# Splitting the combine-weight broadcast by token chunk and issuing the first expert pair's up-projection ahead of the last weight transposes

A Trainium2 kernel in raw Bass, reviewed for correctness before it was run.

## The reference

~~~python
import numpy as np
import jax
import jax.numpy as jnp
def _softmax(x, axis=-1):
    return jax.nn.softmax(x, axis=axis)
def _gelu(x):
    return jax.nn.gelu(x, approximate=True)
def _silu(x):
    return jax.nn.silu(x)
def _sigmoid(x):
    return jax.nn.sigmoid(x)
def _layernorm(x, axis=-1, eps=1e-05):
    m = jnp.mean(x, axis=axis, keepdims=True)
    v = jnp.var(x, axis=axis, keepdims=True)
    return (x - m) / jnp.sqrt(v + eps)
def _scatter_add(tgt, idx, src, axis=0):
    return tgt.at[idx].add(src)
def _segment_sum(src, seg, n):
    return jax.ops.segment_sum(src, seg, n)
kernel_name = 'mk_flamingo_gated_d1_seqx_r8_8afc83'
def setup_inputs(seed: int=0):
    np.random.seed(seed)
    _w = jnp.asarray
    def _rec_inputs():
        import jax
        import jax.numpy as jnp
        _rk = jax.random.key(seed)
        x = -0.0002928 + 1 * jax.random.normal(jax.random.fold_in(_rk, 1), (32, 56, 128), jnp.float32)
        _lenS = 56 - jax.random.randint(jax.random.fold_in(_rk, 7), (32,), 0, max(1, 56 // 4) + 1, jnp.int32)
        _lenS2 = 1500 - jax.random.randint(jax.random.fold_in(_rk, 8), (32,), 0, max(1, 1500 // 4) + 1, jnp.int32)
        _ctx_1024P = jax.random.normal(jax.random.fold_in(_rk, 11), (32, 16, 128), jnp.float32)
        _ctx_1024c = jax.random.dirichlet(jax.random.fold_in(_rk, 511), 0.3 * jnp.ones((16,), jnp.float32), (32, 1500))
        _ctx_1024t = jnp.einsum('bsk,bkd->bsd', _ctx_1024c, _ctx_1024P)
        _ctx_1024t = _ctx_1024t * jax.lax.rsqrt(jnp.mean(jnp.square(_ctx_1024t)) + 1e-12) * 0.953939
        ctx_1024 = -0.000191848 + 0.999787 * (_ctx_1024t + 0.3 * jax.random.normal(jax.random.fold_in(_rk, 611), (32, 1500, 128), jnp.float32))
        _g = jax.random.normal(jax.random.fold_in(_rk, 9001), (2, 1), jnp.float32)
        _g = jnp.sign(_g) * jnp.maximum(jnp.abs(_g), 1.0) + (_g == 0) * 1.0
        g_xattn = _g[0]
        g_ffn = _g[1]
        return (x, ctx_1024, g_xattn, g_ffn)
    x, ctx_1024, g_xattn, g_ffn = _rec_inputs()
    def _L0_xattn_setup():
        import jax, jax.numpy as jnp
        import numpy as np
        D_MODEL = 128
        NUM_HEADS = 16
        DEPTH = D_MODEL // NUM_HEADS
        key = jax.random.key(seed)
        ks = jax.random.split(key, 10)
        B, T, C = (2, 256, 384)
        s = 1.0 / np.sqrt(D_MODEL)
        inp = {'x': jax.random.normal(ks[0], (B, T, D_MODEL), dtype=jnp.float32), 'context': jax.random.normal(ks[1], (B, C, D_MODEL), dtype=jnp.float32), 'Wq': jax.random.normal(ks[2], (D_MODEL, D_MODEL), dtype=jnp.float32) * s, 'bq': jnp.zeros((D_MODEL,), dtype=jnp.float32), 'Wk': jax.random.normal(ks[3], (D_MODEL, D_MODEL), dtype=jnp.float32) * s, 'bk': jnp.zeros((D_MODEL,), dtype=jnp.float32), 'Wv': jax.random.normal(ks[4], (D_MODEL, D_MODEL), dtype=jnp.float32) * s, 'bv': jnp.zeros((D_MODEL,), dtype=jnp.float32), 'Wo': jax.random.normal(ks[5], (D_MODEL, D_MODEL), dtype=jnp.float32) * s, 'bo': jnp.zeros((D_MODEL,), dtype=jnp.float32)}
        return inp
    _L0_xattn_all = _L0_xattn_setup()
    _L0_xattn_in = {k: v for k, v in _L0_xattn_all.items() if k in ('Wq', 'bq', 'Wk', 'bk', 'Wv', 'bv', 'Wo', 'bo')}
    del _L0_xattn_all
    def _L0_ffn_setup():
        import jax, jax.numpy as jnp
        import numpy as np
        NUM_EXPERTS = 160
        TOP_K = 8
        ROUTED_SCALE = 2.5
        HIDDEN = 128
        INTER = 64
        key = jax.random.key(seed)
        ks = jax.random.split(key, 7)
        B, S = (1, 256)
        return {'hidden_states': jax.random.normal(ks[0], (B, S, HIDDEN), dtype=jnp.float32), 'router_w': jax.random.normal(ks[1], (NUM_EXPERTS, HIDDEN), dtype=jnp.float32) * 0.02, 'expert_bias': jnp.zeros((NUM_EXPERTS,), dtype=jnp.float32), 'w_gate': jax.random.normal(ks[2], (NUM_EXPERTS, INTER, HIDDEN), dtype=jnp.float32) * 0.02, 'w_down': jax.random.normal(ks[3], (NUM_EXPERTS, HIDDEN, INTER), dtype=jnp.float32) * 0.02, 'w_gate_shared': jax.random.normal(ks[4], (INTER, HIDDEN), dtype=jnp.float32) * 0.02, 'w_down_shared': jax.random.normal(ks[5], (HIDDEN, INTER), dtype=jnp.float32) * 0.02}
    _L0_ffn_all = _L0_ffn_setup()
    _L0_ffn_in = {k: v for k, v in _L0_ffn_all.items() if k in ('router_w', 'expert_bias', 'w_gate', 'w_down', 'w_gate_shared', 'w_down_shared')}
    del _L0_ffn_all
    return {'x': x, 'ctx_1024': ctx_1024, 'g_xattn': g_xattn, 'g_ffn': g_ffn, 'L0_xattn_Wq': _L0_xattn_in['Wq'], 'L0_xattn_bq': _L0_xattn_in['bq'], 'L0_xattn_Wk': _L0_xattn_in['Wk'], 'L0_xattn_bk': _L0_xattn_in['bk'], 'L0_xattn_Wv': _L0_xattn_in['Wv'], 'L0_xattn_bv': _L0_xattn_in['bv'], 'L0_xattn_Wo': _L0_xattn_in['Wo'], 'L0_xattn_bo': _L0_xattn_in['bo'], 'L0_ffn_router_w': _L0_ffn_in['router_w'], 'L0_ffn_expert_bias': _L0_ffn_in['expert_bias'], 'L0_ffn_w_gate': _L0_ffn_in['w_gate'], 'L0_ffn_w_down': _L0_ffn_in['w_down'], 'L0_ffn_w_gate_shared': _L0_ffn_in['w_gate_shared'], 'L0_ffn_w_down_shared': _L0_ffn_in['w_down_shared']}
def reference(x, ctx_1024, g_xattn, g_ffn, L0_xattn_Wq, L0_xattn_bq, L0_xattn_Wk, L0_xattn_bk, L0_xattn_Wv, L0_xattn_bv, L0_xattn_Wo, L0_xattn_bo, L0_ffn_router_w, L0_ffn_expert_bias, L0_ffn_w_gate, L0_ffn_w_down, L0_ffn_w_gate_shared, L0_ffn_w_down_shared):
    import jax
    import jax.numpy as jnp
    def _L0_xattn_ref(x, context, Wq, bq, Wk, bk, Wv, bv, Wo, bo):
        import jax, jax.numpy as jnp
        import numpy as np
        D_MODEL = 128
        NUM_HEADS = 16
        DEPTH = D_MODEL // NUM_HEADS
        B, T, D = x.shape
        C = context.shape[1]
        H, d = (NUM_HEADS, DEPTH)
        q = x @ Wq.T + bq
        k = context @ Wk.T + bk
        v = context @ Wv.T + bv
        q = q.reshape(B, T, H, d).transpose(0, 2, 1, 3)
        k = k.reshape(B, C, H, d).transpose(0, 2, 1, 3)
        v = v.reshape(B, C, H, d).transpose(0, 2, 1, 3)
        scores = jnp.einsum('bhtd,bhcd->bhtc', q, k) / jnp.sqrt(jnp.asarray(d, x.dtype))
        attn = jax.nn.softmax(scores, axis=-1)
        out = jnp.einsum('bhtc,bhcd->bhtd', attn, v)
        out = out.transpose(0, 2, 1, 3).reshape(B, T, D)
        return out @ Wo.T + bo
    def _L0_ffn_ref(hidden_states, router_w, expert_bias, w_gate, w_down, w_gate_shared, w_down_shared):
        import jax, jax.numpy as jnp
        import numpy as np
        NUM_EXPERTS = 160
        TOP_K = 8
        ROUTED_SCALE = 2.5
        HIDDEN = 128
        INTER = 64
        B, S, H = hidden_states.shape
        x = hidden_states.reshape(-1, H)
        T = x.shape[0]
        logits = x @ router_w.T + expert_bias[None, :]
        probs = jax.nn.sigmoid(logits)
        top_w, top_idx = jax.lax.top_k(probs, TOP_K)
        top_w = top_w / (jnp.sum(top_w, axis=-1, keepdims=True) + 1e-09)
        top_w = top_w * ROUTED_SCALE
        combine = jnp.zeros((T, NUM_EXPERTS), dtype=x.dtype)
        combine = combine.at[jnp.arange(T)[:, None], top_idx].set(top_w)
        h1 = jax.nn.silu(jnp.einsum('th,eih->eti', x, w_gate))
        h1w = h1 * combine.T[:, :, None]
        routed = jnp.einsum('eti,ehi->th', h1w, w_down)
        shared = jax.nn.silu(x @ w_gate_shared.T) @ w_down_shared.T
        return (routed + shared).reshape(B, S, H)
    x = x + jnp.tanh(g_xattn[0]) * _L0_xattn_ref(_layernorm(x, axis=-1), ctx_1024, L0_xattn_Wq, L0_xattn_bq, L0_xattn_Wk, L0_xattn_bk, L0_xattn_Wv, L0_xattn_bv, L0_xattn_Wo, L0_xattn_bo)
    x = x + jnp.tanh(g_ffn[0]) * _L0_ffn_ref(_layernorm(x, axis=-1), L0_ffn_router_w, L0_ffn_expert_bias, L0_ffn_w_gate, L0_ffn_w_down, L0_ffn_w_gate_shared, L0_ffn_w_down_shared)
    return x
_drawn_inputs = setup_inputs
def setup_inputs(seed=0):
    import zlib
    import numpy as np
    out = dict(_drawn_inputs(seed))
    spreads = {'L0_xattn_bq': (0.0, 0.445),
     'L0_xattn_bk': (0.0, 0.8),
     'L0_xattn_bv': (0.0, 0.1),
     'L0_xattn_bo': (0.0, 0.1),
     'L0_ffn_expert_bias': (0.0, 0.666)}
    factors = {'L0_ffn_router_w': 4.207,
     'L0_ffn_w_gate': 4.031,
     'L0_ffn_w_down': 4.01,
     'L0_ffn_w_gate_shared': 3.574,
     'L0_ffn_w_down_shared': 3.493}
    for name, (base, spread) in spreads.items():
        noise = np.random.default_rng([zlib.crc32(name.encode()), seed]).standard_normal(out[name].shape)
        drawn = base * np.exp(spread * noise) if base else spread * noise
        out[name] = jnp.asarray(drawn.astype(out[name].dtype))
    for name, factor in factors.items():
        out[name] = (out[name] * factor).astype(out[name].dtype)
    return out
~~~

## The kernel before

This version passed the check below.

Parts that the change does not touch are left out, as marked.

~~~python
import concourse.bass as bass
from concourse import mybir
from contextlib import ExitStack
def flamingo_gated_block(nc, x, ctx, g_xattn, g_ffn, Wq, bq, Wk, bk, Wv, bv, Wo, bo,
                         router_w, expert_bias, w_gate, w_down, w_gate_shared, w_down_shared, out):
    fp32 = mybir.dt.float32
    fp16 = mybir.dt.float16
    bf16 = mybir.dt.bfloat16
    ALU = mybir.AluOpType
    ACT = mybir.ActivationFunctionType
    AX = mybir.AxisListType
    B, T, D = x.shape
    C = ctx.shape[1]
    H = 16
    d = D // H
    E, I, _ = w_gate.shape
    TOP_K = 8
    ROUTED_SCALE = 2.5
    EPS_LN = 1e-5
    EPS_TOPK = 1e-9
    QSCALE = float(d) ** -0.5
    N = B * T
    PT = 2 * T
    NP = B // 2
    HT = H * T
    KT = 12
    KP = C // KT
    NCH = 3
    CK = C // NCH
    TPC = KT // NCH
    MT = HT // 128
    HG = 4
    GC = HT // HG
    VG = 8
    VC = 3 * T
    OC = 4 * T
    PR = 3
    NTC = 4
    TC = N // NTC
    PPC = NP // NTC
    EP = E // 2
    WPP = EP // (B // 2)
    WR = 4
    LAG = 3
    PREP_AT = {0: [(1, 0), (3, 1), (6, 2)], 1: [(1, 3), (6, 4)]}
    DEN_AT, SPREAD_AT, OUT_AT, NEG_AT = 5, 8, 10, KT - 1
    SM_REST = 21
    EARLY, LATE = (0, 12), (12, NP)
    FIRST, REST = (0, PPC), (PPC, NP)
    CENTRE_REST_AT, VAR_REST_AT, SCALE_REST_AT, TOKENS_REST_AT, Q_REST_AT = (0, 3), (0, 4), (0, 5), (0, 7), (0, 9)
    CONSTANT_AT, BANK_FREE_AT = (1, 11), (2, 1)
    CENTRE_AT, VAR_AT, SCALE_AT = (B, 0), (B, 2), (B, 3)
    TOKENS_AT = {(B, 5): 0, (B, 9): 1, (B + 1, 0): 2}
    LOGITS_AT = {(B + 1, 1): (0, 1), (B + 1, 2): (2, 3)}
    PROB_AT, TOP_AT, COMB_AT = (B + 1, 3), (B + 1, 4), (B + 1, 8)
    COMBT_AT = {(B + 1, 9): 0, (B + 1, 10): 1, (B + 1, 11): 2}
    stk = ExitStack()
    with stk:
        def sb(name, shape, dt=fp32):
            return stk.enter_context(nc.sbuf_tensor(name, shape, dt))
        def sem(name):
            return stk.enter_context(nc.semaphore(name))
# ... lines 63 to 117 left out
        c_scratch = nc.dram_tensor("c_scratch", [EP, 2, N], fp32, kind="Internal").ap()
        w_scratch = nc.dram_tensor("w_scratch", [EP, 128, 4, 128], fp16, kind="Internal").ap()
# ... lines 120 to 143 left out
        bank = [stk.enter_context(nc.psum_tensor(f"bank{i}", [128, 512], fp32)) for i in range(8)]
        ST = [bank[0], bank[1]]
        SM = [bank[2], bank[3]]
        OB = bank[4]
        PJ = [bank[5], bank[6]]
        EB = bank[7]
        SH = bank[4]
        YB = [bank[0], bank[1], bank[2], bank[3]]
        ZB = [bank[4], bank[5], bank[6], bank[7]]
        TOKB = [PJ[1], PJ[1], PJ[1], bank[2]]
        LGB = [bank[2], bank[3], bank[5], bank[6], bank[3], bank[0]]
        CTB = [bank[2], bank[3], bank[5], bank[6], bank[2], bank[3], bank[1], bank[2]]
# ... lines 156 to 162 left out
        S = {name: sem(name) for name in names}
# ... lines 164 to 178 left out
        IDENT, MASKS, V_ONES, K_ONES = 2, 11, 12, 13
        NSMALL = 4
        QROWS = 2 * 16 * 3 * HG
# ... lines 182 to 201 left out
        def aside(step, k, *stages):
            for at, stage in stages:
                if isinstance(step[0], int) and (num(step), k) == at:
                    stage()
        def chunks_at(k, place):
            i = 2 * k + place
            return [] if i == SM_REST or i > MT * NCH else [i - (i > SM_REST)]
        def tile_at(step, k, late):
            j = k - LAG - late
            return (j, back(step, 2), on(step, 2)) if j >= 0 else (j + KT, back(step, 3), on(step, 3))
        def pj(step, kind, c):
            return PJ[(step[1] + 3 * c + "TKV".index(kind)) % 2]
# ... lines 214 to 221 left out
        def _(sp):
# ... lines 223 to 226 left out
            load_x(*FIRST, x_in)
            for n, w in enumerate((Wq, Wk, Wv, Wo)):
                sp.dma_start(w_raw[:, n, :], w).then_inc(weights_in, 16)
            for dst, src in ((bqc, bq), (bkc, bk), (bvc, bv)):
                sp.dma_start(dst[:, :], src.rearrange("(p a) -> p a", a=1)).then_inc(bias_in, 16)
            sp.dma_start(ctx_in[:, 0, :, :], ctx[0].rearrange("(p j) c -> p j c", j=KT)).then_inc(ctx_here[0], 16)
            load_x(*REST, x_rest)
            sp.dma_start(bo_b[:, :], row(bo).to_broadcast([PT, D])).then_inc(small_in, 16)
            sp.dma_start(eb_b[:, :], row(expert_bias).to_broadcast([PT, E])).then_inc(small_in, 16)
            for n, g in enumerate((g_xattn, g_ffn)):
                sp.dma_start(g_raw[:, n:n + 1], row(g).to_broadcast([PT, 1])).then_inc(small_in, 16)
            sp.dma_start(ctx_in[:, 1, :, :], ctx[1].rearrange("(p j) c -> p j c", j=KT)).then_inc(ctx_here[1], 16)
            sp.dma_start(sh_raw[0:I, 0, :], w_gate_shared).then_inc(late_in, 16)
            sp.dma_start(sh_raw[:, 1, 0:I], w_down_shared).then_inc(late_in, 16)
            sp.dma_start(r_raw[:, :, :], router_w.rearrange("(a p) h -> p a h", a=2)).then_inc(late_in, 16)
            def stack_queries(c0, c1):
                sp.wait_ge(q_hi_done, c1)
                sp.wait_ge(q_lo_done, c1)
                cols = slice(c0 * TC, c1 * TC)
                for g in range(HG):
                    for r, part in enumerate((q_hi, q_lo, q_hi)):
                        sp.dma_start(q_stk[32 * r:32 * r + 32, g, cols], part[32 * g:32 * g + 32, cols])\
                          .then_inc(q_rows, 16)
# ... lines 250 to 252 left out
            for h in range(H):
                g, c = (h // 3, h % 3) if h < 12 else (h - 12, 3)
                p0 = 32 * g + (d * c if c < 3 else 0)
                sp.dma_start(wo_m[p0:p0 + d, c, :], woT[d * h:d * h + d, :]).then_inc(wo_rows, 16)
            stack_queries(1, NTC)
            def body(step):
                if on(step, 1):
                    h, u = back(step, 1)
                    b = num((h, u))
                    read, made = (b - 1) * (2 * KT), b * NCH + NCH
                    if not isinstance(h, int):
                        read, made = sp.to_reg(read), sp.to_reg(made)
                    until(sp, st_done, read)
                    sp.wait_ge(k_lo_done, made)
                    for g in range(HG):
                        for r, part in enumerate((0, 0, 1)):
                            sp.dma_start(k_stk[32 * r:32 * r + 32, u, g, :], kparts[32 * g:32 * g + 32, u, part, :])\
                              .then_inc(kst_here[u], 16)
                if on(step, -1) and not (isinstance(step[0], int) and num(step) < 1):
                    h, u = back(step, -1)
                    b = num((h, u))
                    sp.wait_ge(t_done, (b - 1) * NCH)
                    sp.dma_start(ctx_in[:, u, :, :], ctx[bass.ds(b, 1)].rearrange("a (p j) c -> p (a j) c", j=KT))\
                      .then_inc(ctx_here[u], 16)
                if on(step, 1):
                    u = back(step, 1)[1]
                    b = num(back(step, 1))
                    sp.wait_ge(qst_made, b + 1)
                    sp.wait_ge(neg_copied, b + 1)
                    sp.dma_start(q_st[96:97, u, :, :, :].rearrange("p a b c -> p (a b c)"), neg_row[:, :])\
                      .then_inc(row_here[u], 16)
            attention(sp, body, B - 2)
            for i in range(WPP):
                sp.wait_ge(w_stored[i], 16 * (B // 2))
            for n in range(WR):
                sp.dma_start(w_ring[:, n, :, :], w_scratch[n]).then_inc(ring_here[n], 16)
            for c in range(NTC):
                sp.wait_ge(cb_cp, 2 * c + 2)
                sp.dma_start(c_scratch[:, :, c * TC:(c + 1) * TC], combT[0:EP, :, c * TC:(c + 1) * TC])\
                  .then_inc(c_stored, 16)
            sp.wait_ge(c_stored, 16 * NTC)
            def weights_of(n, q):
                for a in range(2):
                    src = c_scratch[n:n + 1, a, :] if isinstance(n, int) else \
                        c_scratch[bass.ds(n, 1)].rearrange("o a t -> o (a t)")[:, a * N:(a + 1) * N]
                    sp.dma_start(c_ring[q][a * I:(a + 1) * I, :], src.to_broadcast([I, N])).then_inc(c_here[q], 16)
            for n in range(WR):
                weights_of(n, n)
            with sp.Fori(1, EP // WR) as i:
                for q in range(WR):
                    used = sp.to_reg(i * (WR * NTC) + (q - WR + 2) * NTC)
                    weighed = sp.to_reg(i * (WR * NTC) + (q - WR + 1) * NTC)
                    sp.wait_ge(dn_done, used)
                    sp.dma_start(w_ring[:, q, :, :], w_scratch[bass.ds(i * WR + q, 1)].rearrange("a p b c -> p (a b) c"))\
                      .then_inc(ring_here[q], 16)
                    sp.wait_ge(h_done, weighed)
                    weights_of(i * WR + q, q)
            for c in range(NTC):
                sp.wait_ge(fin_done, c + 1)
                for b in range(2):
                    sp.dma_start(out.rearrange("(n b) t c -> b t n c", b=2)[b, :, c * PPC:(c + 1) * PPC, :],
                                 xc[b * T:(b + 1) * T, c * PPC:(c + 1) * PPC, :]).then_inc(stored, 16)
            sp.wait_ge(stored, 16 * 2 * NTC)
        @block.gpsimd
        def _(pool):
            made = [0]
            def const(ins):
                made[0] += 1
                ins.then_inc(consts, 1)
                pool.wait_ge(consts, made[0])
            const(pool.memset(ident[:, :], 0.0))
            const(pool.affine_select(out=ident[:, :], in_=ident[:, :], compare_op=ALU.not_equal, fill=1.0,
                                     base=0, pattern=[[-1, 128]], channel_multiplier=1))
            assert made[0] == IDENT
            def load_pair(step):
                for _, i in PREP_AT[step[1]]:
                    h = step[0]
                    until(pool, w_tr, h * WPP + (i + 1 - WPP))
                    pool.dma_start(w_in[:, i, 0, :], gate_pairs[bass.ds(h * WPP + i, 1)].rearrange("a p c -> p (a c)"))\
                        .then_inc(w_here[i], 16)
                    pool.dma_start(w_in[:, i, 1, :].rearrange("p (e c) -> p e c", e=2),
# ... lines 334 to 362 left out
            def add_constant():
                pool.wait_ge(constant_made, 1)
                pool.wait_ge(ln_sub, 2)
                pool.tensor_tensor(xt[:, :, :], xt[:, :, :], bo_b[:, :].unsqueeze(1).to_broadcast([PT, NP, D]),
                                   ALU.add).then_inc(pre_done, 1)
            pool.wait_ge(q_hi_done, 1)
            def body(step):
                if on(step, 0):
# ... lines 371 to 373 left out
                    pool.tensor_tensor(q_blk[:, u, :, :],
                                       q_hi[:, bass.ds(b * T, T)].unsqueeze(1).to_broadcast([D, H, T]),
                                       head_mask[:, :].unsqueeze(2).to_broadcast([D, H, T]), ALU.mult)\
                        .then_inc(qblk_made, 1)
                if on(step, 1):
# ... lines 379 to 381 left out
                if on(step, 1):
                    h, u = back(step, 1)
                    b = num((h, u))
                    until(pool, st_done, (b - 1) * (2 * KT))
                    for g in range(HG):
                        last = pool.tensor_tensor(q_st[0:96, u, g, :, :],
                                                  q_stk[0:96, g, bass.ds(b * T, T)].unsqueeze(1).to_broadcast([96, HG, T]),
                                                  stack_mask[:, :].unsqueeze(2).to_broadcast([96, HG, T]), ALU.mult)
                    last.then_inc(qst_made, 1)
            attention(pool, body, B - 2, {1: ones, 2: add_constant})
        @block.scalar
        def _(act):
# ... lines 394 to 396 left out
            def root(n, p0, p1):
                act.wait_ge(ln_var, n)
                act.activation(stat[:, 3, p0:p1], stat[:, 2, p0:p1], ACT.Sqrt).then_inc(ln_root, 1)
            def query_tokens(c0, c1):
                for c in range(c0, c1):
                    act.wait_ge(xn_tr, c + 1)
                    act.activation(xnT[:, c * TC:(c + 1) * TC], bank[c][:, 0:TC], ACT.Copy).then_inc(xn_cp, 1)
            def queries(c0, c1):
                for c in range(c0, c1):
                    act.wait_ge(q_mm, c + 1)
# ... lines 407 to 427 left out
            def body(step):
                for k in range(KT):
                    j, bt, there = tile_at(step, k, 0)
                    for f in range(2):
                        if there:
                            b = num(bt)
                            act.wait_ge(st_done, b * (2 * KT) + (2 * j + f + 1))
                            if f == 0:
                                until(act, pv_done, b * KT + (j - PR + 1))
# ... lines 437 to 447 left out
            def tokens(c):
                act.wait_ge(xn_tr, NTC + c + 1)
                if c == 0:
                    act.wait_ge(qblk_made, B)
                act.activation(q_hi[:, c * TC:(c + 1) * TC], TOKB[c][:, 0:TC], ACT.Copy).then_inc(xh_cp, 1)
            def sigmoid(n, p0, p1):
                act.wait_ge(lg_biased, (p1 + 2) // 3)
                act.activation(prob[:, p0:p1, :], prob[:, p0:p1, :], ACT.Sigmoid).then_inc(prob_done, 1)
            def weights_out(c):
                if c == 0:
                    act.wait_ge(qst_made, B)
                for a in range(2):
                    act.wait_ge(cb_tr, 2 * c + a + 1)
                    act.activation(combT[0:EP, a, c * TC:(c + 1) * TC], CTB[2 * c + a][0:EP, 0:TC],
                                   ACT.Copy).then_inc(cb_cp, 1)
            def values(bt, bank_v, c):
                u = bt[1]
# ... lines 465 to 474 left out
            def evacuate(step, k):
# ... lines 476 to 479 left out
                if k < 0 and on(step, 2):
                    b = num(back(step, 2))
                    act.wait_ge(neg_tr, b + 1)
                    if not (isinstance(b, int) and b == 0):
                        hp, up = back(step, 3)
                        act.wait_ge(row_here[up], hp * 16 + 16)
                    act.activation(neg_row[:, :], EB[0:MT, 0:64].bitcast(fp16), ACT.Copy).then_inc(neg_copied, 1)
                if on(step, 3) and k - 1 == DEN_AT:
# ... lines 488 to 521 left out
            for t in range(NTC):
                act.wait_ge(z_done, t + 1)
                act.activation(h_f[0:I, t, :], ZB[t][0:I, 0:TC], ACT.Silu).then_inc(s_done, 1)
                act.wait_ge(s_done, t + 1)
                act.activation(h_hi[0:I, t, :], h_f[0:I, t, :], ACT.Copy).then_inc(hh_done, 1)
            weights_out(NTC - 1)
            def silu(n, t, first=False):
                m = n * NTC + (NTC + t)
                act.wait_ge(z_done, m + 1)
                if not (first and t < 2):
                    act.wait_ge(h_done, m - (NTC + 1))
                act.activation(s_act[:, t % 2, :], ZB[t][:, 0:TC], ACT.Silu).then_inc(s_done, 1)
            def hi_part(n, t):
                act.wait_ge(h_done, n * NTC + (t + 1))
                act.activation(h_hi[:, t, :], h_f[:, t, :], ACT.Copy).then_inc(hh_done, 1)
            def pairs(base, first=False):
                for q in range(WR):
                    for t in range(NTC):
# ... lines 540 to 549 left out
            for c in range(NTC):
                act.wait_ge(dn_done, EP * NTC + NTC)
                act.activation(xnT[:, c * TC:(c + 1) * TC], YB[c][:, 0:TC], ACT.Copy).then_inc(y_cp, 1)
        @block.vector
        def _(dve):
# ... lines 555 to 573 left out
            def scale(n, p0, p1):
                dve.wait_ge(ln_root, n)
                link(v.reciprocal(stat[:, 4, p0:p1], stat[:, 3, p0:p1]))
                v.tensor_tensor(xc[:, p0:p1, :], xc[:, p0:p1, :],
                                stat[:, 4, p0:p1].unsqueeze(2).to_broadcast([PT, p1 - p0, D]),
                                ALU.mult).then_inc(ln_done, 1)
            def queries(c0, c1):
                for c in range(c0, c1):
                    dve.wait_ge(q_hi_done, c + 1)
# ... lines 583 to 618 left out
            def body(step):
                for k in range(KT):
# ... lines 621 to 623 left out
                    if on(step, 3) and k == LAG:
                        b = num(back(step, 3))
                        dve.wait_ge(pv_done, b * KT + KT)
                        until(dve, nrm_done, b)
                        v.tensor_copy(o_raw[:, :], OB[:, 0:OC]).then_inc(o_copied, 1)
# ... lines 629 to 644 left out
            def tokens(c):
                if c == 0:
                    dve.wait_ge(q_rows, QROWS)
                dve.wait_ge(xh_cp, c + 1)
                cols = slice(c * TC, (c + 1) * TC)
                v.tensor_copy(xnT[:, cols], TOKB[c][:, 0:TC]).then_inc(xf_cp, 1)
                v.tensor_tensor(q_lo[:, cols], TOKB[c][:, 0:TC], q_hi[:, cols], ALU.subtract).then_inc(xl_cp, 1)
            def biased(groups):
                for q in groups:
# ... lines 654 to 658 left out
                    v.tensor_tensor(prob[:, 3 * q:3 * q + n, :],
                                    LGB[q][0:PT, 0:n * E].rearrange("p (n e) -> p n e", e=E),
                                    eb_b[:, :].unsqueeze(1).to_broadcast([PT, n, E]), ALU.add).then_inc(lg_biased, 1)
            def largest(g, p0, p1):
                dve.wait_ge(prob_done, g)
# ... lines 664 to 668 left out
            def router_weights(p0, p1):
# ... lines 670 to 675 left out
                v.tensor_tensor(comb[:, p0:p1, :], comb[:, p0:p1, :],
                                wsum[:, 2, p0:p1].unsqueeze(2).to_broadcast([PT, p1 - p0, E]), ALU.mult)\
                    .then_inc(comb_done, 1)
            def evacuate(step, k):
                c = k // TPC
                if on(step, 3) and k == OUT_AT and back(step, 3)[1] == 1:
                    h = back(step, 3)[0]
                    dve.wait_ge(op_done, h + 1)
                    if isinstance(h, int) and h == 0:
                        dve.wait_ge(pre_done, 1)
                    v.scalar_tensor_tensor(out=xt[:, bass.ds(h, 1), :], in0=EB[0:PT, 0:D].unsqueeze(1),
                                           scalar=tg[:, 0:1], in1=xt[:, bass.ds(h, 1), :],
                                           op0=ALU.mult, op1=ALU.add).then_inc(x2_done, 1)
                if k >= 0 and on(step, 0):
                    h, u = step
                    b = num(step)
# ... lines 692 to 698 left out
                                               in0=pj(step, "K", c)[:, 0:CK], scalar=bkc[:, 0:1],
                                               in1=kparts[:, u, 0, c * CK:(c + 1) * CK],
                                               op0=ALU.add, op1=ALU.subtract).then_inc(k_lo_done, 1)
                    for at, i in PREP_AT[u]:
                        if at == k:
                            dve.wait_ge(w_hi_done, h * WPP + (i + 1))
                            v.tensor_tensor(w_out[:, i, 1:4:2, :], EB[:, 0:256].rearrange("p (a b) -> p a b", a=2),
                                            w_out[:, i, 0:4:2, :], ALU.subtract).then_inc(w_lo_done, 1)
                if on(step, 3) and k == DEN_AT:
                    b = num(back(step, 3))
                    dve.wait_ge(den_done, b + 1)
                    until(dve, wide_done, b)
                    v.reciprocal(rec[:, :, :], EB[0:PT, 0:8].rearrange("p (a s) -> p a s", a=2)).then_inc(rec_done, 1)
                if on(step, 3) and k == SPREAD_AT:
                    h, u = back(step, 3)
                    b = num((h, u))
                    dve.wait_ge(spread_done, b + 1)
                    if u == 0:
                        until(dve, op_done, h)
                    v.tensor_tensor(o_nrm[:, :, u, :], EB[:, 0:OC].rearrange("p (n t) -> p n t", t=T),
                                    o_raw[:, :].rearrange("p (n t) -> p n t", t=T), ALU.mult).then_inc(nrm_done, 1)
            attention(dve, body)
            dve.wait_ge(x2_done, NP)
            centre(*LATE)
            variance(4, sq_late, *LATE)
            scale(4, *LATE)
            tokens(NTC - 1)
            biased((4, 5))
            largest(2, *LATE)
            router_weights(*LATE)
            for t in range(NTC):
                dve.wait_ge(hh_done, t + 1)
                v.tensor_tensor(h_lo[0:I, t, :], h_f[0:I, t, :], h_hi[0:I, t, :], ALU.subtract).then_inc(hl_done, 1)
            def weigh(i, q, t):
                n = i * WR + q
                m = n * NTC + (NTC + t)
                dve.wait_ge(s_done, m + 1)
                if t == 0:
                    dve.wait_ge(c_here[q], i * 32 + 32)
                dve.wait_ge(hh_done, m - (NTC - 1))
                v.tensor_tensor(h_f[:, t, :], c_ring[q][:, t * TC:(t + 1) * TC], s_act[:, t % 2, :], ALU.mult).then_inc(h_done, 1)
            def lo_part(n, t):
                dve.wait_ge(hh_done, n * NTC + (NTC + t + 1))
                v.tensor_tensor(h_lo[:, t, :], h_f[:, t, :], h_hi[:, t, :], ALU.subtract).then_inc(hl_done, 1)
            def pairs(i, first=False):
                base = i * WR
                for q in range(WR):
                    for t in range(NTC):
                        weigh(i, q, t)
                        if t:
                            lo_part(base + q, t - 1)
                        elif not (first and q == 0):
                            lo_part(base + (q - 1), NTC - 1)
            pairs(0, True)
            with dve.Fori(1, EP // WR) as i:
                pairs(i)
            lo_part(EP - 1, NTC - 1)
            for c in range(NTC):
                dve.wait_ge(y_tr, c + 1)
                v.scalar_tensor_tensor(out=xc[:, c * PPC:(c + 1) * PPC, :],
                                       in0=bank[4 + c][0:PT, :].rearrange("p (n c) -> p n c", c=D),
                                       scalar=tg[:, 1:2], in1=xt[:, c * PPC:(c + 1) * PPC, :],
                                       op0=ALU.mult, op1=ALU.add).then_inc(fin_done, 1)
        @block.tensor
        def _(pe):
            pe.wait_ge(consts, IDENT)
            pe.wait_ge(weights_in, 16 * 4)
            for n in range(4):
                pe.transpose(bank[n][:, 0:D], w_raw[:, n, :], ident[:, :]).then_inc(wp_tr, 1)
            def transpose_tokens(c, bank_c):
                for i in range(PPC):
                    last = pe.transpose(bank_c[:, i * PT:(i + 1) * PT], xc[:, c * PPC + i, :], ident[0:PT, 0:PT])
                last.then_inc(xn_tr, 1)
            pe.wait_ge(wp_cp, 4)
            pe.wait_ge(wp_lo, 2)
            def query_tokens(n, c0, c1):
                pe.wait_ge(ln_done, n)
                for c in range(c0, c1):
                    transpose_tokens(c, bank[c])
            def queries(c0, c1):
                for c in range(c0, c1):
                    pe.wait_ge(xn_cp, c + 1)
                    pe.matmul(bank[c][:, 0:TC], wqT[:, :], xnT[:, c * TC:(c + 1) * TC], start=True, stop=True)\
                      .then_inc(q_mm, 1)
            query_tokens(1, 0, 1)
# ... lines 784 to 804 left out
            def value_product(bt, j):
                h, u = bt
                b = num(bt)
                pe.wait_ge(exp_done, b * (2 * KT) + (2 * j + 2))
                if j % TPC == 0:
                    pe.wait_ge(v_copied, b * NCH + (j // TPC + 1))
                if j == 0:
                    until(pe, o_copied, b)
                for g in range(VG):
                    at, w = (0, VC) if g < 4 else (VC, T)
                    src = VC * g if g < 4 else 4 * VC + T * (g - 4)
                    last = pe.matmul(OB[32 * (g % 4):32 * (g % 4) + 32, at:at + w],
                                     v_sb[0:KP, u, j, g, :], p_exp[0:KP, j % PR, src:src + w],
                                     start=(j == 0 and g < 4), stop=(j == KT - 1), skip_group_check=True)
                last.then_inc(pv_done, 1)
            def scores(bt, j, f):
                h, u = bt
                b = num(bt)
                if j == 0 and f == 0:
                    pe.wait_ge(kst_here[u], h * (16 * 3 * HG) + 16 * 3 * HG)
                    pe.wait_ge(row_here[u], h * 16 + 16)
                until(pe, exp_done, b * (2 * KT) + (2 * j + f - 1))
                for g in (2 * f, 2 * f + 1):
                    last = pe.matmul(ST[f][0:KP, (g % 2) * GC:(g % 2 + 1) * GC],
# ... lines 829 to 842 left out
            def body(step):
                for k in range(KT):
                    js, bs, scores_there = tile_at(step, k, 0)
                    jv, bv_, values_there = tile_at(step, k, 1)
# ... lines 847 to 889 left out
                    if on(step, 0):
                        h, u = step
                        for n, (at, i) in enumerate(PREP_AT[u]):
                            if at == k:
# ... lines 894 to 901 left out
                                last.then_inc(w_tr, 1)
                    if on(step, 3) and k == DEN_AT:
                        b = num(back(step, 3))
                        if on(step, 0):
                            done = [i for at, i in PREP_AT[step[1]] if at < DEN_AT][-1]
                            pe.wait_ge(w_lo_done, step[0] * WPP + (done + 1))
                        else:
                            pe.wait_ge(neg_copied, min(num(back(step, 1)), B))
                            pe.wait_ge(w_lo_done, EP)
                            pe.wait_ge(x2_done, b // 2)
                        pe.wait_ge(o_copied, b + 1)
# ... lines 913 to 915 left out
                        last.then_inc(den_done, 1)
                    if on(step, 3) and k == SPREAD_AT:
                        if on(step, 0):
                            pe.wait_ge(w_lo_done, step[0] * WPP + (PREP_AT[step[1]][-1][1] + 1))
# ... lines 920 to 923 left out
                        last.then_inc(spread_done, 1)
                    if on(step, 3) and k == OUT_AT and back(step, 3)[1] == 1:
                        h = back(step, 3)[0]
                        pe.wait_ge(nrm_done, h * 2 + 2)
# ... lines 928 to 930 left out
                        last.then_inc(op_done, 1)
                    if on(step, 1) and k == NEG_AT:
                        b = num(back(step, 1))
                        if on(step, 0):
# ... lines 935 to 946 left out
            def tokens(c):
                if c == 0:
                    pe.wait_ge(ln_done, 3)
                    pe.wait_ge(v_copied, (B - 1) * NCH)
                elif c == 1:
                    pe.wait_ge(v_copied, (B - 1) * NCH + 2)
                elif c == 2:
                    pe.wait_ge(xl_cp, 2)
                else:
                    pe.wait_ge(ln_done, 4)
                    pe.wait_ge(cb_cp, 5)
                transpose_tokens(c, TOKB[c])
            def logits(groups):
                for q in groups:
                    n = min(3, NP - 3 * q)
                    pe.wait_ge(xf_cp, (3 * q + n - 1) // PPC + 1)
                    if q == 0:
                        pe.wait_ge(sm_maxed, B * (MT * NCH))
                    elif q == 2:
                        pe.wait_ge(v_copied, B * NCH)
                    elif q == 3:
                        pe.wait_ge(xl_cp, 3)
                    elif q == 4:
                        pe.wait_ge(cb_cp, 6)
                    for i in range(n):
                        last = pe.matmul(LGB[q][0:PT, i * E:(i + 1) * E],
                                         xnT[:, (3 * q + i) * PT:(3 * q + i + 1) * PT], rT[:, :], start=True, stop=True)
                    last.then_inc(lg_mm, 1)
            def weights_out(c):
                pe.wait_ge(comb_done, 1 if c < 3 else 2)
                if c == 0:
                    pe.wait_ge(lg_biased, 4)
                elif c == 2:
                    pe.wait_ge(cb_cp, 2)
                elif c == 3:
                    pe.wait_ge(xl_cp, NTC)
                for a in range(2):
                    for i in range(PPC):
                        last = pe.transpose(CTB[2 * c + a][0:EP, i * PT:(i + 1) * PT],
                                            comb[:, c * PPC + i, :].rearrange("p (m a) -> p a m", a=2)[:, a, :],
                                            ident[0:PT, 0:PT])
                    last.then_inc(cb_tr, 1)
            attention(pe, body, B, {1: shared_and_router})
            hilo = ((0, 0), (1, 0), (0, 1))
            xparts = (q_hi, q_lo)
            hparts = (h_hi, h_lo)
            def shared_up(t):
                for i, (a, b) in enumerate(hilo):
                    last = pe.matmul(ZB[t][0:I, 0:TC], sg[:, a, :], xparts[b][:, t * TC:(t + 1) * TC],
                                     start=(i == 0), stop=(i == 2))
                last.then_inc(z_done, 1)
            pe.wait_ge(xl_cp, NTC - 1)
            pe.wait_ge(cb_cp, 4)
            for t in range(NTC - 1):
                shared_up(t)
            pe.wait_ge(x2_done, NP)
            tokens(NTC - 1)
            logits((4, 5))
            pe.wait_ge(xl_cp, NTC)
            shared_up(NTC - 1)
            weights_out(NTC - 1)
            pe.wait_ge(cb_cp, 2 * NTC)
            pe.wait_ge(lg_biased, 6)
            def down(n, t, q, shared=False, end=False):
                pe.wait_ge(hl_done, n * NTC + (NTC + t + 1))
                for i, (a, b) in enumerate(hilo):
                    rows = slice(0, I if shared else 128)
                    w = sd[:, a, :] if shared else w_ring[:, q, 2 + a, :]
                    last = pe.matmul(YB[t][:, 0:TC], w, hparts[b][rows, t, :], start=(shared and i == 0),
                                     stop=(end and i == 2), skip_group_check=True)
                last.then_inc(dn_done, 1)
            def pairs(i, first=False):
                for q in range(WR):
                    n = i * WR + q
                    for t in range(NTC):
                        m = n * NTC + (NTC + t)
                        down(n - 1, t, (q - 1) % WR, shared=first and q == 0)
                        if t == 0:
                            pe.wait_ge(ring_here[q], i * 16 + 16)
                        pe.wait_ge(s_done, m - (NTC - 1))
                        for j, (a, b) in enumerate(hilo):
                            last = pe.matmul(ZB[t][:, 0:TC], w_ring[:, q, a, :], xparts[b][:, t * TC:(t + 1) * TC],
                                             start=(j == 0), stop=(j == 2))
                        last.then_inc(z_done, 1)
            pairs(0, True)
            with pe.Fori(1, EP // WR) as i:
                pairs(i)
            for t in range(NTC):
                down(EP - 1, t, WR - 1, end=True)
            for c in range(NTC):
                pe.wait_ge(y_cp, c + 1)
                for i in range(PPC):
                    last = pe.transpose(bank[4 + c][0:PT, i * D:(i + 1) * D],
                                        xnT[:, (c * PPC + i) * PT:(c * PPC + i + 1) * PT], ident[:, :])
                last.then_inc(y_tr, 1)
_INS = ['x', 'ctx_1024', 'g_xattn', 'g_ffn', 'L0_xattn_Wq', 'L0_xattn_bq', 'L0_xattn_Wk', 'L0_xattn_bk',
        'L0_xattn_Wv', 'L0_xattn_bv', 'L0_xattn_Wo', 'L0_xattn_bo', 'L0_ffn_router_w', 'L0_ffn_expert_bias',
        'L0_ffn_w_gate', 'L0_ffn_w_down', 'L0_ffn_w_gate_shared', 'L0_ffn_w_down_shared']
_OUTS = [((32, 56, 128), 'float32')]
def kernel(**inputs):
    import numpy as _np
    import concourse.bacc as _bacc
    from concourse import mybir as _mybir
    from concourse.bass_utils import run_bass_kernel_spmd as _run
    nc = _bacc.Bacc("TRN2", target_bir_lowering=False, num_devices=1)
    arrays, args = {}, []
    for name in _INS:
        a = _np.ascontiguousarray(inputs[name])
        arrays[f"in_{name}_dram"] = a
        args.append(nc.dram_tensor(f"in_{name}_dram", a.shape, _mybir.dt.from_np(a.dtype), kind="ExternalInput").ap())
    for i, (shape, dtype) in enumerate(_OUTS):
        dt = _mybir.dt.from_np(_np.dtype(dtype))
        args.append(nc.dram_tensor(f"out_{i}_dram", shape, dt, kind="ExternalOutput").ap())
    flamingo_gated_block(nc, *args)
    r = _run(nc, [arrays], core_ids=[0])
    got = tuple(r.results[0][f"out_{i}_dram"] for i in range(len(_OUTS)))
    return got[0]
~~~

## The change

The change shortens the hand-over from attention to the expert loop. The sync engine stores and broadcasts the combine weights of the first three token chunks as soon as they exist, waits for `pv_done` before it fills `c_ring`, and sends the last chunk separately. The tensor engine computes the first pair's up-projections right after the shared expert's, before the last `weights_out`, so the scalar engine has work sooner. Vector waits on `c_here` are renumbered for the extra increments.

~~~diff
--- before.py
+++ after.py
@@ -285,20 +285,23 @@
             for i in range(WPP):
                 sp.wait_ge(w_stored[i], 16 * (B // 2))
             for n in range(WR):
                 sp.dma_start(w_ring[:, n, :, :], w_scratch[n]).then_inc(ring_here[n], 16)
-            for c in range(NTC):
-                sp.wait_ge(cb_cp, 2 * c + 2)
-                sp.dma_start(c_scratch[:, :, c * TC:(c + 1) * TC], combT[0:EP, :, c * TC:(c + 1) * TC])\
-                  .then_inc(c_stored, 16)
-            sp.wait_ge(c_stored, 16 * NTC)
-            def weights_of(n, q):
+            def weights_of(n, q, t0=0, t1=N):
                 for a in range(2):
-                    src = c_scratch[n:n + 1, a, :] if isinstance(n, int) else \
+                    src = c_scratch[n:n + 1, a, t0:t1] if isinstance(n, int) else \
                         c_scratch[bass.ds(n, 1)].rearrange("o a t -> o (a t)")[:, a * N:(a + 1) * N]
-                    sp.dma_start(c_ring[q][a * I:(a + 1) * I, :], src.to_broadcast([I, N])).then_inc(c_here[q], 16)
-            for n in range(WR):
-                weights_of(n, n)
+                    sp.dma_start(c_ring[q][a * I:(a + 1) * I, t0:t1], src.to_broadcast([I, t1 - t0]))\
+                      .then_inc(c_here[q], 16)
+            for c0, c1 in ((0, NTC - 1), (NTC - 1, NTC)):
+                for c in range(c0, c1):
+                    sp.wait_ge(cb_cp, 2 * c + 2)
+                    sp.dma_start(c_scratch[:, :, c * TC:(c + 1) * TC], combT[0:EP, :, c * TC:(c + 1) * TC])\
+                      .then_inc(c_stored, 16)
+                sp.wait_ge(pv_done, B * KT)
+                sp.wait_ge(c_stored, 16 * c1)
+                for n in range(WR):
+                    weights_of(n, n, c0 * TC, c1 * TC)
             with sp.Fori(1, EP // WR) as i:
                 for q in range(WR):
                     used = sp.to_reg(i * (WR * NTC) + (q - WR + 2) * NTC)
                     weighed = sp.to_reg(i * (WR * NTC) + (q - WR + 1) * NTC)
@@ -728,14 +731,19 @@
             router_weights(*LATE)
             for t in range(NTC):
                 dve.wait_ge(hh_done, t + 1)
                 v.tensor_tensor(h_lo[0:I, t, :], h_f[0:I, t, :], h_hi[0:I, t, :], ALU.subtract).then_inc(hl_done, 1)
-            def weigh(i, q, t):
+            def weigh(i, q, t, first=False):
                 n = i * WR + q
                 m = n * NTC + (NTC + t)
                 dve.wait_ge(s_done, m + 1)
-                if t == 0:
-                    dve.wait_ge(c_here[q], i * 32 + 32)
+                if first:
+                    if t == 0:
+                        dve.wait_ge(c_here[q], 32)
+                    if t == NTC - 1:
+                        dve.wait_ge(c_here[q], 64)
+                elif t == 0:
+                    dve.wait_ge(c_here[q], i * 32 + 64)
                 dve.wait_ge(hh_done, m - (NTC - 1))
                 v.tensor_tensor(h_f[:, t, :], c_ring[q][:, t * TC:(t + 1) * TC], s_act[:, t % 2, :], ALU.mult).then_inc(h_done, 1)
             def lo_part(n, t):
                 dve.wait_ge(hh_done, n * NTC + (NTC + t + 1))
@@ -743,9 +751,9 @@
             def pairs(i, first=False):
                 base = i * WR
                 for q in range(WR):
                     for t in range(NTC):
-                        weigh(i, q, t)
+                        weigh(i, q, t, first)
                         if t:
                             lo_part(base + q, t - 1)
                         elif not (first and q == 0):
                             lo_part(base + (q - 1), NTC - 1)
@@ -994,8 +1002,14 @@
                 for i, (a, b) in enumerate(hilo):
                     last = pe.matmul(ZB[t][0:I, 0:TC], sg[:, a, :], xparts[b][:, t * TC:(t + 1) * TC],
                                      start=(i == 0), stop=(i == 2))
                 last.then_inc(z_done, 1)
+            def up(m, t, q):
+                pe.wait_ge(s_done, m - (NTC - 1))
+                for j, (a, b) in enumerate(hilo):
+                    last = pe.matmul(ZB[t][:, 0:TC], w_ring[:, q, a, :], xparts[b][:, t * TC:(t + 1) * TC],
+                                     start=(j == 0), stop=(j == 2))
+                last.then_inc(z_done, 1)
             pe.wait_ge(xl_cp, NTC - 1)
             pe.wait_ge(cb_cp, 4)
             for t in range(NTC - 1):
                 shared_up(t)
@@ -1003,8 +1017,11 @@
             tokens(NTC - 1)
             logits((4, 5))
             pe.wait_ge(xl_cp, NTC)
             shared_up(NTC - 1)
+            pe.wait_ge(ring_here[0], 16)
+            for t in range(NTC):
+                up(NTC + t, t, 0)
             weights_out(NTC - 1)
             pe.wait_ge(cb_cp, 2 * NTC)
             pe.wait_ge(lg_biased, 6)
             def down(n, t, q, shared=False, end=False):
@@ -1020,15 +1037,13 @@
                     n = i * WR + q
                     for t in range(NTC):
                         m = n * NTC + (NTC + t)
                         down(n - 1, t, (q - 1) % WR, shared=first and q == 0)
+                        if first and q == 0:
+                            continue
                         if t == 0:
                             pe.wait_ge(ring_here[q], i * 16 + 16)
-                        pe.wait_ge(s_done, m - (NTC - 1))
-                        for j, (a, b) in enumerate(hilo):
-                            last = pe.matmul(ZB[t][:, 0:TC], w_ring[:, q, a, :], xparts[b][:, t * TC:(t + 1) * TC],
-                                             start=(j == 0), stop=(j == 2))
-                        last.then_inc(z_done, 1)
+                        up(m, t, q)
             pairs(0, True)
             with pe.Fori(1, EP // WR) as i:
                 pairs(i)
             for t in range(NTC):
~~~

## The check

The check is the build for the chip, then a run in the instruction-level simulator with its race detector on. The run must end, and the outputs must be finite and agree with the reference within bounds. The ways it can end:

A. it passes
B. a data race: two accesses to the same memory (SBUF, PSUM or DRAM) that nothing orders, a PSUM bank conflict among them
C. a semaphore race: a wait that different increments can meet, or an increment or clear that is not ordered with a wait and can change what the wait sees
D. deadlock or hang: instructions wait on each other for ever, whether the build finds the cycle, the simulator stops, or the run times out
E. NaN or inf turns up in an output or on the way
F. wrong values: finite, but they differ from the reference by more than the check allows
G. a read of memory that was never written or still holds another tile's data, or an access out of bounds
H. the build refuses the kernel: no space, an operand or instruction that the hardware rules do not allow, or a check of the builder such as low-precision accumulation
I. the chip stops the program with an error

## The review, before the run

**1. `h_hi` and `h_lo` at the hand-over from the shared expert to pair 0.**
- Readers: `down(-1, t, ...)` on PE reads `hparts[b][rows, t, :]`, which is rows 0:64 of both buffers.
- Next writers: `hi_part(0, t)` on ACT writes `h_hi[:, t, :]`, and `lo_part(0, t)` on DVE writes `h_lo[:, t, :]`.
- `hi_part` waits only for `h_done >= n * NTC + (t + 1)`. `lo_part` waits only for `hh_done`. Neither waits for `dn_done`.

Before the change the order came from PE program order. `down(n - 1, t)` was issued, then the up-projection of (n, t) raised `z_done`. From there the chain ran `silu`, `s_done`, `weigh`, `h_done`, `hi_part`, so a new `h_hi` slice implied that the old one had been read.

Now `up(NTC + t, t, 0)` runs before `weights_out(NTC - 1)`, and `pairs(0, True)` skips it with `continue`. So `z_done` reaches 8 before any shared `down`.

Tracing t = 0:
- ACT finishes `weights_out(3)` and `cb_cp` is 8. It runs `silu(0, 0)` at once, because `z_done >= 5` already holds.
- DVE `weigh(0, 0, 0)` needs `s_done >= 5`, `c_here[0] >= 32` and `hh_done >= 1`. None of these depends on a `down`. It raises `h_done` to 1.
- ACT `hi_part(0, 0)` needs only that `h_done` and overwrites `h_hi[:, 0, :]`.
- PE meanwhile passes `cb_cp >= 8`, `lg_biased >= 6` and `hl_done >= 1`, then reads `h_hi[0:64, 0, :]`.

The nearest common point is `cb_tr` = 8, which precedes both accesses. The same holds for t = 1 and 2 and for `h_lo`. If, as in the DVE loop, ACT places `hi_part(0, 3)` after `silu(1, 0)`, then t = 3 is ordered through pair 1's `up`. PE probably reads first in practice, so the numbers may come out right, but nothing orders the accesses.

**2. `c_here[q]` in the first round.** Four DMAs now add 16 each: two for columns 0:1344 and two for the last 448. DVE waits for 32 and then 64. SP issues the second two after `cb_cp >= 8` and `c_stored >= 64`, neither of which implies that DVE passed its wait at 32. The Trainium skill's DMA page says completion is not FIFO per issuing engine and warns about in-flight DMAs sharing one semaphore. The second group goes out only after another store has completed, so this should surface later than point 1.

**3. `c_ring` filled earlier.** Its allocation is not shown. `pv_done >= B * KT` suggests that it reuses attention memory. If it also overlapped late scratch such as `sq_late`, that would be a further race. This cannot be settled from the visible lines.

**Checked and safe**
- `c_stored`: the wait for 48 has exactly three stores issued, and the fourth follows it. The wait for 64 has all four.
- `c_scratch`: the early reads and the fourth store touch disjoint columns.
- `c_here` in the loop: 64 after round 0, plus 32 per trip, matching `i * 32 + 64`. SP waits `h_done` before refilling.
- `ZB` banks 4 to 7: each early `up` waits `s_done >= t + 1`. Earlier users of these banks are covered by the `cb_cp >= 4`, `xl_cp`, `lg_biased >= 4` and `x2_done >= NP` waits. `CTB[6]` and `CTB[7]` are banks 1 and 2.
- Operands of the early `up`: `xl_cp >= NTC` covers `q_hi` and `q_lo`; `ring_here[0] >= 16` covers the ring slot.
- Deadlock: ACT's shared `Silu` needs only `z_done` up to 4, and SP issues the ring loads before its `cb_cp` waits. No cycle appears.
- `z_done` order is still shared 0–3, then pair 0 t = 0–3. Arithmetic, shapes and dtypes are unchanged.

Least trust: `continue` in PE's `pairs`, which removes the only ordering between `down(-1, t)` and the overwrite of `h_hi` and `h_lo`.

Chances: A 7%, B 67%, C 20%, D 1%, E 1%, F 2%, G 1%, H 1%, I 0%.
Forecast: B.

## The result

The version failed with a data race.

~~~text
RaceCondition: Single-core race (core 0)
WRITE(k_stk) without proper synchronization with prior op READ(k_stk) which is DVE instruction #1192, but this WRITE is only synchronized with DVE instructions through #1191.
Prior Instruction I-2767 : DVE TensorTensor wait:S[hh_done]>=1 out=[dt.float16@ctT_set+1792:[[6000, 64], [1, 448]]] in=[dt.float32@k_stk_set:[[6000, 64], [1, 448]], dt.float16@ctT_set:[[6000, 64], [1, 448]]] op=AluOpType.subtract  update:S[hl_done]++1
Current Instruction I-2777 : DVE TensorTensor wait:S[hh_done]>=1 out=[dt.float32@k_stk_set:[[6000, 128], [1, 448]]] in=[dt.float32@v_sb_set:[[6144, 128], [1, 448]], dt.float32@ctT_set+1792:[[3000, 128], [1, 448]]] op=AluOpType.mult  update:S[h_done]++1
~~~

## The repair

A later version passed the same check. Against the failing version:

~~~diff
--- before.py
+++ after.py
@@ -529,18 +529,20 @@
                 act.activation(h_hi[0:I, t, :], h_f[0:I, t, :], ACT.Copy).then_inc(hh_done, 1)
             weights_out(NTC - 1)
             def silu(n, t, first=False):
                 m = n * NTC + (NTC + t)
                 act.wait_ge(z_done, m + 1)
                 if not (first and t < 2):
                     act.wait_ge(h_done, m - (NTC + 1))
                 act.activation(s_act[:, t % 2, :], ZB[t][:, 0:TC], ACT.Silu).then_inc(s_done, 1)
             def hi_part(n, t):
+                if isinstance(n, int) and n == 0:
+                    act.wait_ge(dn_done, t + 1)
                 act.wait_ge(h_done, n * NTC + (t + 1))
                 act.activation(h_hi[:, t, :], h_f[:, t, :], ACT.Copy).then_inc(hh_done, 1)
             def pairs(base, first=False):
                 for q in range(WR):
                     for t in range(NTC):
                         f = first and q == 0
                         silu(base + q, t, f)
                         if t:
                             hi_part(base + q, t - 1)
@@ -730,28 +732,32 @@
             largest(2, *LATE)
             router_weights(*LATE)
             for t in range(NTC):
                 dve.wait_ge(hh_done, t + 1)
                 v.tensor_tensor(h_lo[0:I, t, :], h_f[0:I, t, :], h_hi[0:I, t, :], ALU.subtract).then_inc(hl_done, 1)
             def weigh(i, q, t, first=False):
                 n = i * WR + q
                 m = n * NTC + (NTC + t)
                 dve.wait_ge(s_done, m + 1)
+                if first and q == 0:
+                    dve.wait_ge(hl_done, t + 1)
                 if first:
                     if t == 0:
                         dve.wait_ge(c_here[q], 32)
                     if t == NTC - 1:
                         dve.wait_ge(c_here[q], 64)
                 elif t == 0:
                     dve.wait_ge(c_here[q], i * 32 + 64)
                 dve.wait_ge(hh_done, m - (NTC - 1))
                 v.tensor_tensor(h_f[:, t, :], c_ring[q][:, t * TC:(t + 1) * TC], s_act[:, t % 2, :], ALU.mult).then_inc(h_done, 1)
             def lo_part(n, t):
+                if isinstance(n, int) and n == 0:
+                    dve.wait_ge(dn_done, t + 1)
                 dve.wait_ge(hh_done, n * NTC + (NTC + t + 1))
                 v.tensor_tensor(h_lo[:, t, :], h_f[:, t, :], h_hi[:, t, :], ALU.subtract).then_inc(hl_done, 1)
             def pairs(i, first=False):
                 base = i * WR
                 for q in range(WR):
                     for t in range(NTC):
                         weigh(i, q, t, first)
                         if t:
                             lo_part(base + q, t - 1)
~~~

## Which parts matter

Each of these was run through the same check:

- only the part of the repair at lines 538 to 538 (from `act.wait_ge(h_done, n * NTC + (t + 1))`) of the failing version: failed with a data race, as before
- only the part of the repair at lines 739 to 739 (from `if first:`) of the failing version: failed with a data race ("RaceCondition: Single-core race (core 0) / WRITE(ctT) without proper synchronization with prior op READ(ctT) which is PE instruction #7607, but this WRITE is only synchronized with PE instructions through #7605. / Prior Instruction I-5488 :  PE Matmult out=[dt.float32@bank0_set:[[512, 128], [1, 448]]] in=[dt.float16@ctT_set:[[6000, 64], [1, 448]], dt.float16@sd_set+128:[[256, 64], [1, 128]]] start_tensor_calc=False stop_tensor_calc=False tile_size=(64, 128) tile_position=(0, 0) ")
- only the part of the repair at lines 749 to 749 (from `dve.wait_ge(hh_done, n * NTC + (NTC + t + 1))`) of the failing version: failed with a data race, as before
- the repair without its part at lines 538 to 538 (from `act.wait_ge(h_done, n * NTC + (t + 1))`) of the failing version: failed with a data race ("RaceCondition: Single-core race (core 0) / WRITE(ctT) without proper synchronization with prior op READ(ctT) which is PE instruction #7607, but this WRITE is only synchronized with PE instructions through #7605. / Prior Instruction I-5492 :  PE Matmult out=[dt.float32@bank0_set:[[512, 128], [1, 448]]] in=[dt.float16@ctT_set:[[6000, 64], [1, 448]], dt.float16@sd_set+128:[[256, 64], [1, 128]]] start_tensor_calc=False stop_tensor_calc=False tile_size=(64, 128) tile_position=(0, 0) ")
- the repair without its part at lines 739 to 739 (from `if first:`) of the failing version: failed with a data race, as before
- the repair without its part at lines 749 to 749 (from `dve.wait_ge(hh_done, n * NTC + (NTC + t + 1))`) of the failing version: passed the check

## Why

**The fault.** The reported pair is on `h_f`, and both instructions are on DVE. The tool's `k_stk_set` is the memory behind `h_f`.

- Prior: `v.tensor_tensor(h_lo[0:I, t, :], h_f[0:I, t, :], h_hi[0:I, t, :], ALU.subtract)` in the shared-expert loop. It has 64 rows, waits `hh_done` >= 1 and updates `hl_done`, so t = 0.
- Current: the multiply in `weigh`, which writes `h_f[:, t, :]`. It has 128 rows and updates `h_done`. Its wait is `m - (NTC - 1)` = 1, so m = 4, which is pair 0, t = 0.

The write must come after the subtract has finished reading. Both are on DVE, but the checker does not accept DVE's program order as proof. It wants a semaphore path.

Before the change there was one. PE `down(-1, t)` waited `hl_done` >= t + 1. The up-projection came next in PE order and raised `z_done`; `silu` raised `s_done`; `weigh` waited for it.

The change issues `up(NTC + t, t, 0)` before `weights_out(NTC - 1)`, ahead of every `down`, and skips it in `pairs` with `continue`. Now `s_done` >= 5 says nothing about `hl_done`.

What is left appears to run from `comb_done` = 2 to the last `weights_out` transposes, then `cb_tr`, and then ACT, which issues `silu` afterwards. `comb_done` is raised by the last operation of `router_weights(*LATE)`, directly before the shared loop. That fits "through #1191" with the subtract at #1192.

**A second fault from the same cut.** `hi_part(0, t)` overwrites `h_hi`, which `down(-1, t)` reads on PE. It waits only for `h_done`. With only the `weigh` part applied, the checker named a PE matmul reading `ctT_set` at offset 0 with `sd_set+128` into bank 0. That is `h_hi`, t = 0, with `sd[:, 1, :]`, the second of the three products in `down(-1, 0)`. #7606 would be the first product and #7605 the instruction before `down`, which fits the last transpose of `weights_out(NTC - 1)`. The writer is cut off in the printed message; `hi_part(0, 0)` is the first later writer of that slice.

**The repair.**

- `dve.wait_ge(hl_done, t + 1)` in `weigh`, for pair 0, replaces the lost path for `h_f`. Without it the check failed as before.
- `act.wait_ge(dn_done, t + 1)` in `hi_part`, for n = 0, orders the overwrite after `down(-1, t)`, which is increment t + 1 of `dn_done`. Without it the `ctT` race remained.
- `dve.wait_ge(dn_done, t + 1)` in `lo_part` is not needed. The repair without it passed. `lo_part(0, t)` waits `hh_done` >= 4 + t + 1, which `hi_part(0, t)` raises after its own `dn_done` wait.

So the first two waits are the smallest repair shown. They are real orderings and do more than quiet the checker. The first slots the `weigh` write after the subtract's completion; the second holds ACT until PE has read.

**What has nothing to do with it.** The split store and broadcast, the `pv_done` wait and the 32/64 thresholds on `c_here` stay untouched in the version that passed.

**Not settled.** The number of increments is counted from visible code, but the exact instructions behind #1191 and #7605 are inferred. Whether slice t = 3 of `h_hi` needed its own wait depends on lines left out of ACT's `pairs`.

## On a chip

The reported `h_f` pair probably does no harm: by the code three other DVE subtracts stand between reader and writer, and the Trainium skill's VectorE page says the next operation waits for the pipeline to empty, though it adds that one which is not held starts earlier, and it measures stale reads rather than overwritten ones. The `h_hi` overwrite against PE's `down(-1, t)` crosses engines with, at least for t = 0 to 2, no semaphore path that orders the two accesses, so a late PE would multiply pair 0's data into the shared expert's sum and give wrong values; whether the timing ever allows that is not shown.

## The review in hindsight

The letter and the root were right: the review named the `continue` in PE's `pairs` and the early `up` as cutting the old chain, and its "nearest common point is `cb_tr` = 8" agrees with the tool's #1191 and #7605. The `h_hi` race it traced is real, as the run with only the `weigh` part shows.

It missed the pair reported first. It listed the waits of `weigh(0, 0, 0)` and wrote "None of these depends on a `down`. It raises `h_done` to 1." It did not ask what `weigh` overwrites. The output is `h_f[:, t, :]`, whose last reader is the shared subtract that raises `hl_done`. The old chain carried that too, through `pe.wait_ge(hl_done, ...)` in `down`. So "the only ordering between `down(-1, t)` and the overwrite of `h_hi` and `h_lo`" understates what the line removed. The review names no wait that orders this pair.

The 20% for a semaphore race on `c_here` was spent on code that passed unchanged.

## What to carry to other kernels

When work is moved ahead of an instruction that used to gate it, list every buffer that the gate itself read or wrote, every wait that it carried and, for each wait, every buffer that relied on it further down the chain. Include buffers read and rewritten by one engine: this check wants a semaphore path or an explicit drain there too, and the lost path may have run through another engine. Fix the earliest writer in the new chain first, because a later writer that waits on it may then need no wait of its own. Check each one: here `lo_part` needed none after `hi_part`, but `hi_part`, which waits on `weigh`, still did.
